# A change to a kernel

A Trainium2 kernel in raw Bass for eight cores. Each change is traced through the code before it is run; then its result is given, and at the end why.

## The inputs

From the reference program:

~~~python
kernel_name = 'mk_recurrent_d1_jaxref_2048_cbf732'
def setup_inputs(seed: int = 0):
    np.random.seed(seed)
    _w = jnp.asarray
    def _L0_attn_setup():
        import jax, jax.numpy as jnp
        import numpy as np
        D_MODEL = 2048
        NHEAD = 16
        LN_EPS = 1e-05
        key = jax.random.key(seed)
        ks = jax.random.split(key, 6)
        scale = 1.0 / np.sqrt(D_MODEL)
        return {'x': jax.random.normal(ks[0], (4, 4096, D_MODEL), dtype=jnp.float32), 'Wq': jax.random.normal(ks[1], (D_MODEL, D_MODEL), dtype=jnp.float32) * scale, 'Wv': jax.random.normal(ks[2], (D_MODEL, D_MODEL), dtype=jnp.float32) * scale, 'Wg': jax.random.normal(ks[3], (D_MODEL, D_MODEL), dtype=jnp.float32) * scale, 'Wo': jax.random.normal(ks[4], (D_MODEL, D_MODEL), dtype=jnp.float32) * scale, 'beta': jnp.full((NHEAD,), -0.2, dtype=jnp.float32), 'ln_g': jnp.ones((D_MODEL,), dtype=jnp.float32), 'ln_b': jnp.zeros((D_MODEL,), dtype=jnp.float32)}
    _L0_attn_in = _L0_attn_setup()
    def _L0_ffn_setup():
        import jax, jax.numpy as jnp
        import numpy as np
        DIM = 2048
        INNER = 4 * DIM
        EPS = 1e-05
        def simple_rms_norm(x):
            d = x.shape[-1]
            n = jnp.linalg.norm(x, axis=-1, keepdims=True)
            return x / jnp.maximum(n, 1e-12) * jnp.sqrt(jnp.asarray(d, x.dtype))
        def activation_quant(x):
            scale = 127.0 / jnp.clip(jnp.max(jnp.abs(x), axis=-1, keepdims=True), EPS)
            return jnp.clip(jnp.round(x * scale), -128, 127) / scale
        def weight_quant(w):
            scale = 1.0 / jnp.clip(jnp.mean(jnp.abs(w)), EPS)
            return jnp.clip(jnp.round(w * scale), -1, 1) / scale
        def ste(x, q):
            return x + jax.lax.stop_gradient(q - x)
        def bitlinear158(x, w):
            xn = simple_rms_norm(x)
            xq = ste(xn, activation_quant(xn))
            wq = ste(w, weight_quant(w))
            return jnp.einsum('bsi,oi->bso', xq, wq)
        key = jax.random.key(seed)
        k1, k2, k3 = jax.random.split(key, 3)
        x = jax.random.normal(k1, (4, 2048, DIM), dtype=jnp.float32)
        w1 = jax.random.normal(k2, (INNER, DIM), dtype=jnp.float32) * DIM ** (-0.5)
        w2 = jax.random.normal(k3, (DIM, INNER), dtype=jnp.float32) * INNER ** (-0.5)
        return {'x': x, 'w1': w1, 'w2': w2}
    _L0_ffn_in = _L0_ffn_setup()
    _d = {
        "L0_attn_x": _L0_attn_in["x"],
        "L0_attn_Wq": _L0_attn_in["Wq"],
        "L0_attn_Wv": _L0_attn_in["Wv"],
        "L0_attn_Wg": _L0_attn_in["Wg"],
        "L0_attn_Wo": _L0_attn_in["Wo"],
        "L0_attn_beta": _L0_attn_in["beta"],
        "L0_attn_ln_g": _L0_attn_in["ln_g"],
        "L0_attn_ln_b": _L0_attn_in["ln_b"],
        "L0_ffn_w1": _L0_ffn_in["w1"],
        "L0_ffn_w2": _L0_ffn_in["w2"],
    }
    _x0 = _d["L0_attn_x"]
    _d["L0_attn_x"] = jax.random.normal(jax.random.fold_in(jax.random.key(seed), 1), (2, 16384, 2048), dtype=_x0.dtype)
    del _x0
    return _d
~~~

## The kernel

This version passes the check below. Parts that the changes do not touch are left out, as marked.

~~~python
import numpy as np
import ml_dtypes
import concourse.bass as bass
import concourse.mybir as mybir
from concourse.bass_utils import run_bass_kernel_spmd
from contextlib import ExitStack
F32 = mybir.dt.float32
BF16 = mybir.dt.bfloat16
FP8 = mybir.dt.float8e4
I32 = mybir.dt.int32
AF = mybir.ActivationFunctionType
ALU = mybir.AluOpType
# ... lines 13 to 16 left out
TOK = 4096
# ... lines 18 to 21 left out
SQD = 45.254833995939045
# ... lines 23 to 29 stand in the diff
EARLY_AT = (0, 4, 10)
# ... lines 31 to 33 left out
        self.sem, self.n, self.table = sem, 0, table
    def up(self, *name, k=1):
        self.n += k
        if name:
            self.table[name] = self.n
        return k
    def mark(self, *name):
        self.table[name] = self.n
    def at(self, *name):
        return self.table.get(name, 1)
# ... lines 44 to 50 stand in the diff
    return [ABS_BASE[st] + g for g in share(ABS_SHARE[st], s)]
# ... lines 52 to 55 left out
    return [k for k in range(12, 25) if slot_step(k) == s]
# ... lines 57 to 62 stand in the diff
    return share(QUANT_SHARE[st], s)
def ring_attn(hf, st, c):
    return 64 * hf + 16 * st + c
# ... lines 66 to 83 left out
def quad_tile(qd, t):
    a, pz = divmod(qd, 2)
# ... lines 86 to 108 left out
def _program(nc, tables):
# ... lines 110 to 128 left out
    with ExitStack() as ctx:
        base = (nc.sbuf_base + 63) // 64 * 64
        spot = [0]
        def at(name, width, dtyp, off):
            return nc.alloc_sbuf_tensor_at(name, [128, width], dtyp, offset=base + off)
        OX, OY, ORING, OZ = 0, 65536, 131072, 147456
        OXT, OROW, OMACC, OBG, OQST, OP, OSM = 163840, 172032, 176128, 178176, 194560, 198656, 206848
        xn = at("xn", 32768, BF16, OX)
        y = at("y", 32768, BF16, OY)
        wr = [at(f"wr{i}", 2048, BF16, ORING + 4096 * i) for i in range(4)]
        sumy = at("sumy", 2048, F32, OZ)
        sumq = at("sumq", 2048, F32, OZ + 8192)
        xs = [at(f"xs{i}", 2048, F32, OZ + 8192 * i if i < 2 else OY + 8192 * (i - 2)) for i in range(4)]
        xt = [at(f"xt{i}", 512, F32, OXT + 2048 * i) for i in range(4)]
        xti = [at(f"xti{i}", 512, I32, OXT + 2048 * i) for i in range(4)]
        meanb = at("meanb", 512, F32, OROW)
        rsb = at("rsb", 512, F32, OROW + 2048)
        macc = [at("macc0", 512, F32, OMACC), at("macc1", 512, F32, OP + 4096)]
        bg = [at(f"bg{i}", 1024, F32, OBG + 4096 * i) for i in range(4)]
        bgi = [at(f"bgi{i}", 1024, I32, OBG + 4096 * i) for i in range(4)]
# ... lines 149 to 165 left out
        vt = [at(f"vt{i}", 512, F32, OX + 49152 + 2048 * i) for i in range(2)]
        sg = [at(f"sg{i}", 512, F32, OX + 53248 + 2048 * i) for i in range(2)]
        sin = [at(f"sin{i}", 512, BF16, OX + 57344 + 1024 * i) for i in range(4)]
# ... lines 169 to 175 left out
        sg4 = [at(f"sg4{i}", 512, F32, OX + 53248 + 2048 * i if i < 2 else OQST + 2048 * (i - 2)) for i in range(4)]
# ... lines 177 to 182 left out
        xres = [at(f"xres{i}", 512, F32, OP + 2048 * i) for i in range(4)]
# ... lines 184 to 218 left out
        BASE = [small(f"BASE{i}", 64, BF16) for i in range(2)]
        zsum = small("zsum", 8)
        cons = small("cons", 2)
        wcol = small("wcol", 8)
        fh = small("fh", 32)
        assert OSM + spot[0] <= 212800, spot[0]
        ps = [ctx.enter_context(nc.psum_tensor(f"ps{i}", [128, 512], F32)) for i in range(8)]
        def tally(name):
            return Tally(ctx.enter_context(nc.semaphore(name)), tables.setdefault(name, {}))
        T = tally("t_done")
        V = tally("v_done")
        S = tally("s_done")
# ... lines 231 to 234 left out
        P = tally("p_done")
        PF = [[tally(f"pref_loaded{h}{j}") for j in range(4)] for h in range(5)]
        BG = [tally(f"bg_loaded{i}") for i in range(4)]
# ... lines 238 to 241 left out
        XR = [tally(f"res_loaded{i}") for i in range(4)]
        SI = [tally(f"s_loaded{i}") for i in range(4)]
# ... lines 244 to 246 left out
        def xn_at(c, n):
            return xn[:, 2048 * c + 512 * n:2048 * c + 512 * n + 512]
        def y_at(c, n):
            return y[:, 2048 * c + 512 * n:2048 * c + 512 * n + 512]
        def tok(t, n):
            return t[:, 512 * n:512 * n + 512]
# ... lines 253 to 284 left out
        def sync(b):
            def load_x(n, m):
                i = 4 * n + m
                if n == 4 and m < 2:
                    b.wait_ge(V.sem, V.at("yg", 0, 63))
                elif i >= 4:
                    b.wait_ge(V.sem, V.at("xst", i - 4 if i < 6 else i - 2))
                r = 512 * n + 128 * m
                k = xs_at(i)
                b.dma_start(out=xs[k][:, :], in_=x_d[r:r + 128, :]).then_inc(XS[k].sem, XS[k].up("x", i, k=16))
# ... lines 295 to 309 stand in the diff
                if g < 4:
                    b.wait_ge(T.sem, T.at("pz", 22))
                elif g < 260:
# ... lines 313 to 315 left out
                b.dma_start(out=bg[g % 4][:, :], in_=bg_src(k)).then_inc(BG[g % 4].sem, BG[g % 4].up("bg", g, k=16))
# ... lines 317 to 337 left out
            for st in (GV, GG, GO):
                for s in range(64):
# ... lines 340 to 353 stand in the diff
                        load_pair(QUANT_BASE[st] + j)
                    if st == GO and s % 2 == 1:
# ... lines 356 to 359 left out
                b.wait_ge(T.sem, T.at("blk", r - 4))
# ... lines 361 to 393 left out
        def pool(b):
# ... lines 395 to 397 left out
                    b.wait_ge(T.sem, T.at("blk", r - 4))
                b.dma_start(out=wr[r % 4][:, :], in_=W_d[st][c]).then_inc(RG[r % 4].sem, RG[r % 4].up("w", r, k=16))
            def load_pref(g):
                old = home_before(g)
                if old >= 0:
                    b.wait_ge(T.sem, T.at("pz", old))
                elif PREF_HOME[g] == 4:
# ... lines 405 to 407 left out
                    b.dma_start(out=t[:, :], in_=xp_d[128 * i:128 * i + 128, :]).then_inc(sem.sem, sem.up("p", i, k=16))
# ... lines 409 to 415 stand in the diff
                if c == 0:
                    b.tensor_copy(tok(sumy, n), y_at(c, n)).then_inc(P.sem, P.up("sumy", hf, s))
                else:
                    b.wait_ge(P.sem, P.at("sumy", hf, s - 4))
                    b.tensor_tensor(tok(sumy, n), tok(sumy, n), y_at(c, n), ALU.add).then_inc(P.sem, P.up("sumy", hf, s))
# ... lines 421 to 424 left out
                    b.wait_ge(P.sem, P.at("sumq", hf, s - 4))
                b.tensor_tensor(tok(sumq, n), tok(sumq, n), sqt[s % 2][:, :], ALU.add).then_inc(P.sem, P.up("sumq", hf, s))
# ... lines 427 to 447 left out
            for k in range(16, 128):
                if k + 3 < 128:
                    load_w((k + 3) // 64, (k + 3) // 16 % 4, (k + 3) % 16)
                hf, st, c = k // 64, k // 16 % 4, k % 16
                if st == GV:
                    for s in range(4 * c, 4 * c + 4):
                        add_sum(hf, s)
# ... lines 455 to 460 stand in the diff
            for i in range(2):
                b.wait_ge(SS[i].sem, SS[i].at("s", 1, 14 + i))
            def load_xq(blk, c):
                i = 128 + 16 * blk + c
                b.wait_ge(V.sem, V.at("xqi", i - 4))
                b.wait_ge(S.sem, S.at("xq", i - 4))
                b.dma_start(out=xt[i % 4][:, :], in_=xT_d[blk, c]).then_inc(XP[i % 4].sem, XP[i % 4].up("xt", i, k=16))
# ... lines 468 to 478 left out
                        b.wait_ge(T.sem, T.at("up", 0, 63))
# ... lines 480 to 488 left out
            def load_units(blk, x):
                for j in range(4):
                    u = 4 * x + j
                    b.wait_ge(OS[j].sem, OS[j].n)
                    b.dma_start(out=two(xres[j][:, :]), in_=unit(xT_d, blk, u)).then_inc(XR[j].sem, XR[j].up("x", blk, u, k=16))
                    hi, th = QUADRANT[x]
                    oc, t0 = 8 * hi + 2 * j, 512 * (blk % 4) + 256 * th
                    b.dma_start(out=two(sin[j][:, :]), in_=s_d[blk // 4, oc:oc + 2, :, t0:t0 + 256].rearrange("o p t -> p o t")
# ... lines 497 to 508 stand in the diff
                b.dma_start(out=unit(out_d, blk, u), in_=two(xres[j][:, :])).then_inc(OS[j].sem, OS[j].up("o", blk, u, k=16))
# ... lines 510 to 518 left out
            for pz in range(4):
                for j in range(4):
                    oc = 4 * pz + j
# ... lines 522 to 524 left out
                    b.dma_start(out=sin[j][:, :], in_=s_d[0, oc, :, 0:512]).then_inc(SI[j].sem, SI[j].up("s", 0, oc, k=16))
                for qd in QUADS[pz]:
                    for i in range(5):
                        store_combo(qd, i)
# ... lines 529 to 535 stand in the diff
                    if blk == 1:
# ... lines 537 to 549 left out
        def vector(b):
            def own():
                b.wait_ge(V.sem, V.n)
# ... lines 553 to 555 left out
            def x_sub(n, m):
                i = 4 * n + m
                h = xs_at(i)
                b.wait_ge(XS[h].sem, XS[h].at("x", i))
                own()
                for k in range(4):
                    b.bn_stats(bst[:, 6 * k:6 * k + 6], xs[h][:, 512 * k:512 * k + 512]
                               ).then_inc(V.sem, V.up("xst", i))
                own()
                b.bn_aggr(mv[:, 2 * m:2 * m + 2], bst[:, :]).then_inc(V.sem, V.up())
                if m == 3:
                    own()
                    b.tensor_copy(MEAN[:, 4 * n:4 * n + 4], mv[:, 0:8:2]).then_inc(V.sem, V.up())
                    own()
                    b.tensor_copy(VAR[:, 4 * n:4 * n + 4], mv[:, 1:8:2]).then_inc(V.sem, V.up("xvar", n))
            def x_rows(n, banks):
                b.wait_ge(T.sem, T.at("bmean", n))
# ... lines 573 to 579 stand in the diff
            def x_max(n, c):
                i = 16 * n + c
                b.wait_ge(S.sem, S.at("xsq", i))
                own()
                acc = macc_of(n)
                if c == 0:
                    b.tensor_copy(acc[:, :], xsq[i % 2][:, :]).then_inc(V.sem, V.up("xmax", i))
                else:
                    b.tensor_tensor(acc[:, :], acc[:, :], xsq[i % 2][:, :], ALU.max).then_inc(V.sem, V.up("xmax", i))
            def x_chunk(n, c):
                i = 16 * n + c
                t = xt[i % 4]
                b.wait_ge(XT[i % 4].sem, XT[i % 4].at("xt", i))
                own()
# ... lines 594 to 604 stand in the diff
                own()
                b.reciprocal(f[:, 16:24], f[:, 8:16]).then_inc(V.sem, V.up())
                own()
                b.scalar_tensor_tensor(f[:, 16:24], f[:, 0:8], 0.5, f[:, 16:24], ALU.mult, ALU.mult).then_inc(V.sem, V.up())
                own()
                b.scalar_tensor_tensor(f[:, 8:16], f[:, 8:16], 0.5, f[:, 16:24], ALU.mult, ALU.add).then_inc(V.sem, V.up())
            def x_final(n, bank):
                cc = slice(4 * n, 4 * n + 4)
                b.wait_ge(T.sem, T.at("mtr", n))
                own()
                b.reduce_max(fx[:, 0:4], ps[bank][:, :].rearrange("p (m f) -> p m f", m=4), AX.X
                             ).then_inc(V.sem, V.up("xmx", n))
                b.tensor_tensor(fx[:, 4:8], RS[:, cc], RS[:, cc], ALU.mult).then_inc(V.sem, V.up())
                own()
                b.scalar_tensor_tensor(fx[:, 4:8], VAR[:, cc], float(D), fx[:, 4:8], ALU.mult, ALU.mult
                                       ).then_inc(V.sem, V.up())
                own()
                b.tensor_scalar(fx[:, 0:8], fx[:, 0:8], 1e-34, None, ALU.max).then_inc(V.sem, V.up("xn2", n))
                b.wait_ge(S.sem, S.at("xnrm", n))
                refine(fx)
                own()
                b.tensor_scalar(fx[:, 12:16], fx[:, 12:16], 1e-12, None, ALU.max).then_inc(V.sem, V.up())
                own()
                b.reciprocal(fx[:, 16:20], fx[:, 12:16]).then_inc(V.sem, V.up())
                own()
                b.tensor_scalar(fx[:, 16:20], fx[:, 16:20], SQD, None, ALU.mult).then_inc(V.sem, V.up())
                own()
                b.tensor_tensor(fx[:, 20:24], fx[:, 8:12], RS[:, cc], ALU.mult).then_inc(V.sem, V.up())
                own()
                b.tensor_tensor(fx[:, 20:24], fx[:, 20:24], fx[:, 16:20], ALU.mult).then_inc(V.sem, V.up())
                own()
                b.tensor_scalar(fx[:, 20:24], fx[:, 20:24], 1e-5, None, ALU.max).then_inc(V.sem, V.up())
                own()
                b.reciprocal(fx[:, 0:4], fx[:, 20:24]).then_inc(V.sem, V.up())
                b.tensor_scalar(E1[:, cc], fx[:, 20:24], 1.0 / 127.0, None, ALU.mult).then_inc(V.sem, V.up())
                own()
                b.scalar_tensor_tensor(fx[:, 0:4], fx[:, 16:20], 127.0, fx[:, 0:4], ALU.mult, ALU.mult
                                       ).then_inc(V.sem, V.up())
                own()
                b.tensor_tensor(AQ[:, cc], fx[:, 0:4], RS[:, cc], ALU.mult).then_inc(V.sem, V.up("xfin", n))
# ... lines 645 to 697 left out
                b.wait_ge(X.sem, X.at("xt", i))
# ... lines 699 to 701 left out
                b.tensor_tensor(xti[i % 4][:, :], xt[i % 4][:, :], rsb[:, :], ALU.mult).then_inc(V.sem, V.up("xqi", i))
# ... lines 703 to 726 left out
            b.wait_ge(T.sem, T.at("pz", 23))
# ... lines 728 to 740 left out
# ... lines 741 to 753 stand in the diff
            def quant_share(st, s, n=64):
                for j in (quant_steps(st, s) if n == 64 else share(QUANT_SHARE[st], s, n)):
                    quant_pair(QUANT_BASE[st] + j)
            for hf in range(2):
                if hf == 1:
                    b.wait_ge(S.sem, S.at("abs", 255))
                    own()
                    b.reduce_sum(wcol[:, 0:1], absw[:, 0:128], AX.X).then_inc(V.sem, V.up())
                    b.reduce_sum(wcol[:, 1:2], absw[:, 128:256], AX.X).then_inc(V.sem, V.up("wtot"))
                    b.wait_ge(T.sem, T.at("wtot"))
                    own()
# ... lines 765 to 771 stand in the diff
                            own()
                            b.tensor_scalar(E1[:, :], E1[:, :], wcol[:, 2:3], None, ALU.mult).then_inc(V.sem, V.up("e1"))
                        quant_share(Q, s)
                for s, (c, n) in enumerate(steps(hf, GV)):
# ... lines 776 to 779 left out
                    b.wait_ge(T.sem, T.at("mm", hf, GV, s))
# ... lines 781 to 798 left out
                b.wait_ge(P.sem, P.at("sumq", hf, 63))
                for n in range(4):
                    own()
                    b.tensor_tensor(nrmt[n % 2][:, :], tok(sumy, n), tok(sumy, n), ALU.mult).then_inc(V.sem, V.up())
                    b.wait_ge(T.sem, T.at("ymsq", hf, n))
                    own()
                    b.scalar_tensor_tensor(tok(sumq, n), ps[4 + n][:, :], 1.0 / D, nrmt[n % 2][:, :],
# ... lines 806 to 812 stand in the diff
                    b.wait_ge(V.sem, V.at("nrm2", hf, s))
                    b.scalar_tensor_tensor(y_at(c1, n1), nrmt[s % 2][:, :], lnb[:, c1:c1 + 1], gate[s % 4][:, :],
                                           ALU.add, ALU.mult).then_inc(V.sem, V.up("yg", hf, s))
                for s, (c, n) in enumerate(steps(hf, GG)):
                    own()
                    b.tensor_tensor(nrmt[s % 2][:, :], y_at(c, n), tok(sumy, n), ALU.subtract
                                    ).then_inc(V.sem, V.up("nrm1", hf, s))
# ... lines 820 to 825 stand in the diff
                        quant_share(GG, s)
# ... lines 827 to 844 stand in the diff
# ... lines 845 to 847 left out
                        quant_share(GO, s)
# ... lines 849 to 852 left out
                b.wait_ge(T.sem, T.at("up", blk, ic))
# ... lines 854 to 859 left out
            def up_stats(blk, ic):
# ... lines 861 to 871 left out
                elif blk > 0:
                    b.tensor_tensor(hsum[p][:, :], hsum[p][:, :], hsq[i % 2][:, :], ALU.add
                                    ).then_inc(V.sem, V.up("acc", blk, ic))
# ... lines 875 to 900 stand in the diff
# ... lines 901 to 919 left out
            def t_ops(blk, p, k0, k1):
                (ha, ta, sign), (hb, tb) = (T_PAIR[p][0] + (T_PAIR[p][2],)), T_PAIR[p][1]
                for kc in range(k0, k1):
# ... lines 923 to 926 left out
                        b.wait_ge(T.sem, T.at("blk", ring_down(blk, 8 * p0 + 2 * a0 + 1)))
                    b.tensor_tensor(t_at(t), h_at(blk, 32 * ha + kc)[:, 256 * ta:256 * ta + 256],
                                    h_at(blk, 32 * hb + kc)[:, 256 * tb:256 * tb + 256],
                                    ALU.add if sign > 0 else ALU.subtract).then_inc(V.sem, V.up("t", blk, p, kc))
            def part(t, i):
                return t[:, 512 * i:512 * i + 512]
# ... lines 933 to 939 stand in the diff
                b.tensor_tensor(two(vt[u % 2][:, :]), two(vt[u % 2][:, :]), e2_half(QUADRANT[u // 4][1]), ALU.mult
# ... lines 941 to 1069 left out
        def scalar(b):
            def own():
                b.wait_ge(S.sem, S.n)
# ... lines 1073 to 1078 left out
            def x_rs(n):
                b.wait_ge(V.sem, V.at("xvar", n))
                own()
                b.activation(lnv[:, :], VAR[:, 4 * n:4 * n + 4], AF.Ln, bias=eps).then_inc(S.sem, S.up())
                own()
                b.activation(RS[:, 4 * n:4 * n + 4], lnv[:, :], AF.Exp, scale=-0.5).then_inc(S.sem, S.up("xrs", n))
            def x_nrm(n):
                b.wait_ge(V.sem, V.at("xn2", n))
                b.activation(fx[:, 8:16], fx[:, 0:8], AF.Sqrt).then_inc(S.sem, S.up("xnrm", n))
            def x_sq(n, c):
                i = 16 * n + c
                b.wait_ge(V.sem, V.at("xc", i))
                if i >= 2:
                    b.wait_ge(V.sem, V.at("xmax", i - 2))
                b.activation(xsq[i % 2][:, :], xt[i % 4][:, :], AF.Square).then_inc(S.sem, S.up("xsq", i))
# ... lines 1094 to 1108 left out
            def pref_base(g):
# ... lines 1110 to 1112 left out
                    b.wait_ge(T.sem, T.at("pz", g - 2))
                for jj in range(4):
                    b.activation(BASE[p][:, 16 * jj:16 * jj + 16], expc[p][:, 16 * jj:16 * jj + 16], AF.Exp,
                                 bias=pbias[p][:, jj:jj + 1]).then_inc(S.sem, S.up("base", g))
# ... lines 1117 to 1123 left out
            def evac(hf, st, s, c, n, bank):
                b.wait_ge(T.sem, T.at("mm", hf, st, s))
                if st == Q:
                    if hf == 1 and s == 0:
                        b.wait_ge(T.sem, T.at("mm", 0, GO, 63))
# ... lines 1129 to 1135 left out
                else:
# ... lines 1137 to 1140 left out
                    b.activation(sst[c % 2][:, 512 * n:512 * n + 512], ps[bank][:, :], AF.Copy
                                 ).then_inc(S.sem, S.up("ev", hf, st, s))
            def absmean(st, s):
                for g in abs_share(st, s):
# ... lines 1145 to 1150 stand in the diff
                for c in range(16):
                    x_sq(n, c)
# ... lines 1153 to 1184 left out
            def q_conv(blk, c):
                i = 128 + 16 * blk + c
                b.wait_ge(V.sem, V.at("xqi", i))
                if blk < 2 and c == 0:
                    b.wait_ge(T.sem, T.at("mm", 1, GG, 63))
                b.activation(xq[blk % 2][:, 512 * c:512 * c + 512], xti[i % 4][:, :], AF.Copy
                             ).then_inc(S.sem, S.up("xq", i))
            for hf in range(2):
                if hf == 1:
                    for s, (c, n) in enumerate(steps(1, Q)):
# ... lines 1195 to 1200 stand in the diff
                        b.wait_ge(P.sem, P.at("sumq", hf, s - 2))
                    if hf == 1 and s < 2:
                        b.wait_ge(SS[1].sem, SS[1].at("s", 0, 15))
                    if c == 0:
                        b.activation(tok(sumq, n), y_at(c, n), AF.Square).then_inc(S.sem, S.up("ysq", hf, s))
                    else:
# ... lines 1207 to 1237 stand in the diff
                i = 64 * blk + ic
# ... lines 1239 to 1255 left out
                    square(blk, ic)
# ... lines 1257 to 1262 stand in the diff
                                q_conv(blk + 1, k)
# ... lines 1264 to 1289 left out
                for u in range(16):
# ... lines 1291 to 1303 stand in the diff
            b.wait_ge(V.sem, V.at("init"))
            def spread(bank, src, n):
                for m in range(4):
                    mm = b.matmul(ps[bank][:, 128 * m:128 * m + 128], wide(src[:, 4 * n + m:4 * n + m + 1]), ident[:, :],
                                  start=True, stop=True)
                return mm
            def x_rows(n, banks):
                b.wait_ge(S.sem, S.at("xrs", n))
                if n > 0:
                    b.wait_ge(V.sem, V.at("rsb", n - 1))
                spread(banks[0], MEAN, n).then_inc(T.sem, T.up("bmean", n))
                spread(banks[1], RS, n).then_inc(T.sem, T.up("brs", n))
            def x_maxes(n, bank):
                b.wait_ge(V.sem, V.at("xmax", 16 * n + 15))
                for m in range(4):
                    mm = b.matmul(ps[bank][:, 128 * m:128 * m + 128], macc_of(n)[:, 128 * m:128 * m + 128], ident[:, :],
                                  start=True, stop=True)
                mm.then_inc(T.sem, T.up("mtr", n))
            def pref_group(g):
                b.wait_ge(S.sem, S.at("base", g))
                for jj in range(4):
                    i = 4 * g + jj
                    for k in range(4):
                        mm = b.matmul(ps[4 + k][0:16, :], BASE[g % 2][:, 16 * jj:16 * jj + 16],
# ... lines 1328 to 1337 left out
                mm.then_inc(T.sem, T.up("mm", hf, st, s))
# ... lines 1339 to 1357 left out
                    b.wait_ge(P.sem, P.at("xn", 16 * n + 15))
# ... lines 1359 to 1375 left out
            for dc in range(16):
                mm = b.matmul(ps[7][:, 16 * dc:16 * dc + 16], zb[0:16, 128 * dc:128 * dc + 128], id16[0:16, :],
# ... lines 1378 to 1380 left out
            for hf in range(2):
                if hf == 1:
                    for s, (c, n) in enumerate(steps(1, Q)):
                        if s == 1:
                            b.wait_ge(V.sem, V.at("wtot"))
                            b.matmul(ps[4][:, 0:2], ones[:, :], wcol[:, 0:2], start=True, stop=True
                                     ).then_inc(T.sem, T.up("wtot"))
# ... lines 1388 to 1394 stand in the diff
                    if s >= 4:
                        b.wait_ge(V.sem, V.at("scan", hf, s - 4))
                    else:
                        b.wait_ge(S.sem, S.at("ev", hf, Q, 63))
                        b.wait_ge(V.sem, V.at("xmx", 3 if hf == 0 else 7))
                    if hf == 0 and n == 0:
# ... lines 1401 to 1403 left out
                        for dc in range(16):
                            mm = b.matmul(ps[4][:, c:c + 1], wr[r % 4][:, 128 * dc:128 * dc + 128],
                                          zT[:, 16 * dc + c:16 * dc + c + 1], start=(dc == 0), stop=(dc == 15))
                        mm.then_inc(T.sem, T.up("carry", c))
                    project(hf, GV, s, c, n, s % 4)
                for s, (c, n) in enumerate(steps(hf, GG)):
                    if s >= 4:
                        b.wait_ge(S.sem, S.at("ev", hf, GG, s - 4))
# ... lines 1412 to 1435 stand in the diff
                    if c == 0:
                        b.wait_ge(V.sem, V.at("yg", hf, 60 + n))
                    project(hf, GO, s, c, n, s % 4)
            def up(blk, ic):
                r = ring_up(blk, ic // 2)
                bank = up_bank(blk, ic)
                if ic >= EARLY + 4 or 4 <= ic < EARLY:
                    b.wait_ge(V.sem, V.at("u", blk, ic - 4))
                elif ic >= EARLY and blk == 0:
                    b.wait_ge(S.sem, S.at("ev", 1, GO, 60 + ic - EARLY))
                elif ic >= EARLY and blk == 1:
                    b.wait_ge(V.sem, V.at("v", 0, 8 + ic - EARLY))
                elif ic >= EARLY:
                    b.wait_ge(V.sem, V.at("sum", blk - 1, 8 + ic - EARLY))
                elif blk == 0:
                    b.wait_ge(V.sem, V.at("qrow", 1, 2))
                elif blk == 1:
                    b.wait_ge(V.sem, V.at("u", 0, EARLY - 4 + ic))
                elif blk == 2:
                    b.wait_ge(V.sem, V.at("qrow", 2, 2))
                else:
                    b.wait_ge(V.sem, V.at("u", blk - 1, 60 + ic))
                if ic % 2 == 0:
                    b.wait_ge(RF[r % 4].sem, RF[r % 4].at("w", r))
                if ic == 0:
                    b.wait_ge(S.sem, S.at("xq", 128 + 16 * blk + 15))
                for dc in range(16):
                    mm = b.matmul(ps[bank][:, :], wf[r % 4][:, 2048 * (ic % 2) + 128 * dc:2048 * (ic % 2) + 128 * dc + 128],
                                  xq[blk % 2][:, 512 * dc:512 * dc + 512], start=(dc == 0), stop=(dc == 15))
                mm.then_inc(T.sem, T.up("up", blk, ic))
                if ic % 2 == 1:
                    T.mark("blk", r)
# ... lines 1468 to 1503 left out
                        mm.then_inc(T.sem, T.up("blk", r))
# ... lines 1505 to 1556 left out
                            mm.then_inc(T.sem, T.up("blk", r))
# ... lines 1558 to 1594 left out
        xc = np.ascontiguousarray(x[seq, t0:t0 + TOK])
# ... lines 1596 to 1610 left out
~~~

## The check

Each version is built for the chip and then run in the instruction-level simulator with its race detector on. The run must end, and the outputs must be finite and agree with the reference within bounds. A version can fail by a data race, a semaphore race, a deadlock, NaN or inf, wrong values, a read of memory that it has not written, or a refusal by the build. The simulator fills memory that was never written with NaN and refuses most reads of bytes that still belong to an earlier tile.

## Change 1, to the kernel above

~~~diff
--- before.py
+++ after.py
@@ -23,7 +23,7 @@
 SQI = 90.50966799187809
 Q, GV, GG, GO = 0, 1, 2, 3
 ABS_SHARE = {0: 24, 1: 90, 2: 100, 3: 42}
-QUANT_SHARE = {0: 42, 1: 16, 2: 14, 3: 32, 4: 24}
+QUANT_SHARE = {0: 36, 1: 20, 2: 20, 3: 32, 4: 20}
 EARLY = 8
 NE = EARLY // 2
 SPLIT = 5
@@ -44,7 +44,7 @@
 def share(total, s, steps=64):
     return range(total * s // steps, total * (s + 1) // steps)
 ABS_BASE = {0: 0, 1: 24, 2: 114, 3: 214}
-QUANT_BASE = {0: 0, 1: 42, 2: 58, 3: 72, 4: 104}
+QUANT_BASE = {0: 0, 1: 36, 2: 56, 3: 76, 4: 108}
 def abs_share(st, s):
     if st == 0:
         return [ABS_BASE[0] + g for g in share(ABS_SHARE[0], s - 48, 16)] if s >= 48 else []
@@ -57,6 +57,10 @@
 def home_before(g):
     old = [i for i in range(g) if PREF_HOME[i] == PREF_HOME[g]]
     return old[-1] if old else -1
+def o0_step(i):
+    return 5 + i * 58 // 63
+def o0_chunks(s):
+    return [divmod(i + 64, 16) for i in range(64) if o0_step(i) == s]
 def quant_steps(st, s):
     if st == Q:
         return share(QUANT_SHARE[Q], s, 56) if s < 56 else []
@@ -295,15 +299,15 @@
             def load_xt(n, c):
                 i = 16 * n + c
                 if i >= 4:
-                    if i < 68:
-                        b.wait_ge(P.sem, P.at("xn", i - 4))
-                    else:
-                        b.wait_ge(V.sem, V.at("xn", i - 4))
+                    b.wait_ge(P.sem, P.at("xn", i - 4))
                     b.wait_ge(S.sem, S.at("xsq", i - 4))
                 b.dma_start(out=xt[i % 4][:, :], in_=xT_d[n, c]).then_inc(XT[i % 4].sem, XT[i % 4].up("xt", i, k=16))
             def load_xq(blk, c):
                 i = 128 + 16 * blk + c
-                b.wait_ge(V.sem, V.at("xn", i - 4) if i < 132 else V.at("xqi", i - 4))
+                if i < 132:
+                    b.wait_ge(P.sem, P.at("xn", i - 4))
+                else:
+                    b.wait_ge(V.sem, V.at("xqi", i - 4))
                 b.wait_ge(S.sem, S.at("xq", i - 4) if i >= 132 else S.at("xsq", i - 4))
                 b.dma_start(out=xt[i % 4][:, :], in_=xT_d[blk, c]).then_inc(XT[i % 4].sem, XT[i % 4].up("xt", i, k=16))
             def load_bg(g, k):
@@ -340,14 +344,14 @@
                     for g in abs_share(st, s):
                         load_bg(g, g)
                     if st == GO:
-                        n, r = 4 + s // 16, s % 16
                         if s < 4:
                             load_x(4, s)
-                        if n < 7 and r in (8, 10, 12, 14):
-                            load_x(n + 1, (r - 8) // 2)
-                        if r >= 8:
-                            load_xt(n, 2 * (r - 8))
-                            load_xt(n, 2 * (r - 8) + 1)
+                            load_xt(4, s)
+                        for n, c in o0_chunks(s):
+                            if (n, c) < (7, 12):
+                                load_xt(n + (c + 4) // 16, (c + 4) % 16)
+                            if n < 7 and c in (1, 2, 5, 8):
+                                load_x(n + 1, (1, 2, 5, 8).index(c))
             for st in range(4):
                 for s in range(64):
                     for j in quant_steps(st, s):
@@ -409,7 +413,9 @@
             def x_norm(n, c):
                 i = 16 * n + c
                 b.wait_ge(V.sem, V.at("xc", i))
-                b.tensor_tensor(xn_at(c, n), xt[i % 4][:, :], rsb[:, :], ALU.mult).then_inc(P.sem, P.up("xn", i))
+                if n >= 4 and c == 0:
+                    b.wait_ge(T.sem, T.at("mm", 0, GG, 60 + n - 4))
+                b.tensor_tensor(xn_at(c, n % 4), xt[i % 4][:, :], rsb[:, :], ALU.mult).then_inc(P.sem, P.up("xn", i))
             def add_sum(hf, s):
                 c, n = divmod(s, 4)
                 b.wait_ge(V.sem, V.at("y", hf, s))
@@ -455,6 +461,10 @@
                         if c > 0:
                             add_square(hf, s)
                 if st == GO:
+                    if hf == 0:
+                        for s in range(4 * c, 4 * c + 4):
+                            for xnn, xc in o0_chunks(s):
+                                x_norm(xnn, xc)
                     b.wait_ge(S.sem, S.at("ev", hf, GO, 4 * c + 3))
                     b.dma_start(out=s_d[hf, c], in_=sst[c % 2][:, :]
                                 ).then_inc(SS[c % 2].sem, SS[c % 2].up("s", hf, c, k=16))
@@ -497,12 +507,13 @@
                                 ).then_inc(SI[j].sem, SI[j].up("s", blk, u, k=16))
             def finish(blk, u):
                 j = u % 4
+                t = sg4[j if blk else j % 2]
                 b.wait_ge(S.sem, S.at("silu", blk, u))
                 b.wait_ge(SI[j].sem, SI[j].at("s", blk, u))
-                b.tensor_tensor(sg4[j][:, :], sg4[j][:, :], sin[j][:, :], ALU.mult).then_inc(P.sem, P.up("gs", blk, u))
+                b.tensor_tensor(t[:, :], t[:, :], sin[j][:, :], ALU.mult).then_inc(P.sem, P.up("gs", blk, u))
                 b.wait_ge(XR[j].sem, XR[j].at("x", blk, u))
                 b.wait_ge(P.sem, P.at("gs", blk, u))
-                b.tensor_tensor(xres[j][:, :], xres[j][:, :], sg4[j][:, :], ALU.add).then_inc(P.sem, P.up("fin", blk, u))
+                b.tensor_tensor(xres[j][:, :], xres[j][:, :], t[:, :], ALU.add).then_inc(P.sem, P.up("fin", blk, u))
             def store_unit(blk, u):
                 j = u % 4
                 b.wait_ge(P.sem, P.at("fin", blk, u))
@@ -529,7 +540,8 @@
                     load_quad(qd + 1)
                 for j in range(4):
                     oc = 4 * pz + j
-                    b.wait_ge(V.sem, V.at("out", 0, oc))
+                    finish(0, oc)
+                    b.wait_ge(P.sem, P.at("fin", 0, oc))
                     b.dma_start(out=out_d[0, oc], in_=xres[j][:, :]).then_inc(OS[j].sem, OS[j].up("o", 0, oc, k=16))
             for blk in range(1, 8):
                 for ic in range(EARLY, 64):
@@ -573,7 +585,7 @@
                 own()
                 b.tensor_copy(meanb[:, :], ps[banks[0]][:, :]).then_inc(V.sem, V.up("meanb", n))
                 b.wait_ge(T.sem, T.at("brs", n))
-                if 0 < n <= 4:
+                if n > 0:
                     b.wait_ge(P.sem, P.at("xn", 16 * n - 1))
                 own()
                 b.tensor_copy(rsb[:, :], ps[banks[1]][:, :]).then_inc(V.sem, V.up("rsb", n))
@@ -594,11 +606,6 @@
                 b.tensor_tensor(t[:, :], t[:, :], meanb[:, :], ALU.subtract).then_inc(V.sem, V.up("xc", i))
                 if c > 0:
                     x_max(n, c - 1)
-                if n >= 4:
-                    if c == 0:
-                        b.wait_ge(T.sem, T.at("mm", 0, GG, 60 + n - 4))
-                    b.wait_ge(V.sem, V.at("xc", i))
-                    b.tensor_tensor(xn_at(c, n % 4), t[:, :], rsb[:, :], ALU.mult).then_inc(V.sem, V.up("xn", i))
                 if c == 15:
                     x_max(n, c)
             def refine(f):
@@ -741,13 +748,9 @@
             def quant_pair(j):
                 for hh in range(2):
                     g = 256 + 2 * j + hh
-                    b.wait_ge(BG[g % 4].sem, BG[g % 4].at("bg", g))
-                    col = wcol[:, 4:5] if j < 64 else wcol[:, 5:6]
-                    own()
-                    b.tensor_scalar(bgi[g % 4][:, :], bg[g % 4][:, :], col, None, ALU.mult).then_inc(V.sem, V.up())
+                    b.wait_ge(S.sem, S.at("qs", g))
                     if hh == 0 and j >= 2:
                         b.wait_ge(QS[j % 2].sem, QS[j % 2].at("q", j - 2))
-                    own()
                     b.tensor_scalar(qst[j % 2][:, 1024 * hh:1024 * hh + 1024], bgi[g % 4][:, :], 1.0, -1.0,
                                     ALU.min, ALU.max, saturate=False).then_inc(V.sem, V.up("qf", g))
                 V.mark("quant", j)
@@ -765,7 +768,7 @@
                     b.tensor_scalar(wcol[:, 2:4], ps[4][:, 0:2], 1.0 / (INNER * D), 1e-5, ALU.mult, ALU.max
                                     ).then_inc(V.sem, V.up("wmean"))
                     own()
-                    b.reciprocal(wcol[:, 4:6], wcol[:, 2:4]).then_inc(V.sem, V.up())
+                    b.reciprocal(wcol[:, 4:6], wcol[:, 2:4]).then_inc(V.sem, V.up("wscale"))
                     for s in range(64):
                         if s == 4:
                             x_final(7, 5)
@@ -806,7 +809,6 @@
                                            ALU.mult, ALU.subtract).then_inc(V.sem, V.up())
                     own()
                     b.tensor_scalar(tok(sumq, n), tok(sumq, n), 0.0, None, ALU.max).then_inc(V.sem, V.up("yvar", hf, n))
-                b.wait_ge(S.sem, S.at("yrs", hf))
                 def gated(s):
                     c1, n1 = divmod(s, 4)
                     b.wait_ge(S.sem, S.at("ev", hf, GG, s))
@@ -820,6 +822,8 @@
                     if s > 0:
                         gated(s - 1)
                     b.wait_ge(V.sem, V.at("nrm1", hf, s))
+                    if s < 4:
+                        b.wait_ge(S.sem, S.at("yrs", hf, s))
                     b.scalar_tensor_tensor(nrmt[s % 2][:, :], nrmt[s % 2][:, :], lng[:, c:c + 1], tok(sumq, n),
                                            ALU.mult, ALU.mult).then_inc(V.sem, V.up("nrm2", hf, s))
                     if hf == 1:
@@ -827,18 +831,16 @@
                 gated(63)
                 for s in range(64):
                     if hf == 0:
-                        n, r = 4 + s // 16, s % 16
                         if s < 4:
                             x_sub(4, s)
-                        if r == 3 and n > 4:
-                            x_final(n - 1, 5)
-                        if r == 7:
-                            x_rows(n, (6, 7))
-                        if r >= 8:
-                            x_chunk(n, 2 * (r - 8))
-                            x_chunk(n, 2 * (r - 8) + 1)
-                        if n < 7 and r in (9, 11, 13, 15):
-                            x_sub(n + 1, (r - 9) // 2)
+                        for n, c in o0_chunks(s):
+                            if c == 0:
+                                x_rows(n, (6, 7))
+                            x_chunk(n, c)
+                            if n > 4 and c == 3:
+                                x_final(n - 1, 5)
+                            if n < 7 and c in (1, 4, 7, 10):
+                                x_sub(n + 1, (1, 4, 7, 10).index(c))
                     else:
                         if s in (3, 36):
                             q_rows(s // 32, (5, 6, 7))
@@ -875,26 +877,13 @@
             def down_evac(blk, pz):
                 def scale(j):
                     b.wait_ge(T.sem, T.at("down", blk, pz))
+                    if 4 * pz + j >= 2:
+                        b.wait_ge(S.sem, S.at("silu", blk, 4 * pz + j - 2))
                     own()
                     b.tensor_tensor(vt[j % 2][:, :], ps[4 * (pz % 2) + j][:, :], e2b[:, :], ALU.mult
                                     ).then_inc(V.sem, V.up("v", blk, 4 * pz + j))
-                def finish(j):
-                    oc = 4 * pz + j
-                    b.wait_ge(S.sem, S.at("silu", blk, oc))
-                    b.wait_ge(SI[j].sem, SI[j].at("s", blk, oc))
-                    b.tensor_tensor(sg[j % 2][:, :], sg[j % 2][:, :], sin[j][:, :], ALU.mult).then_inc(V.sem, V.up())
-                    b.wait_ge(XR[j].sem, XR[j].at("x", blk, oc))
-                    own()
-                    b.tensor_tensor(xres[j][:, :], xres[j][:, :], sg[j % 2][:, :], ALU.add
-                                    ).then_inc(V.sem, V.up("out", blk, oc))
-                scale(0)
-                scale(1)
-                finish(0)
-                scale(2)
-                finish(1)
-                scale(3)
-                finish(2)
-                finish(3)
+                for j in range(4):
+                    scale(j)
             def combo(qd, piece):
                 i, q = divmod(piece, 4)
                 k = (5 * qd + i) % 4
@@ -933,7 +922,7 @@
             def out_unit(blk, u, x, y):
                 if u >= 2:
                     b.wait_ge(S.sem, S.at("silu", blk, u - 2))
-                elif blk > 1:
+                else:
                     b.wait_ge(S.sem, S.at("silu", blk - 1, 14 + u))
                 b.tensor_tensor(vt[u % 2][:, :], x, y, ALU.add).then_inc(V.sem, V.up("sum", blk, u))
                 b.wait_ge(V.sem, V.at("sum", blk, u))
@@ -1145,6 +1134,15 @@
                     b.wait_ge(BG[g % 4].sem, BG[g % 4].at("bg", g))
                     b.activation(bg[g % 4][:, :], bg[g % 4][:, :], AF.Abs, accum_out=absw[:, g:g + 1]
                                  ).then_inc(S.sem, S.up("abs", g))
+            def quant_scale(st, s, n=64):
+                for j in (quant_steps(st, s) if n == 64 else share(QUANT_SHARE[st], s, n)):
+                    j += QUANT_BASE[st]
+                    for g in (256 + 2 * j, 257 + 2 * j):
+                        b.wait_ge(BG[g % 4].sem, BG[g % 4].at("bg", g))
+                        if g == 256:
+                            b.wait_ge(V.sem, V.at("wscale"))
+                        b.activation(bgi[g % 4][:, :], bg[g % 4][:, :], AF.Copy,
+                                     scale=wcol[:, 4:5] if j < 64 else wcol[:, 5:6]).then_inc(S.sem, S.up("qs", g))
             order = q0_steps()
             x_rs(0)
             for n in range(4):
@@ -1195,6 +1193,10 @@
                         if s == 4:
                             x_nrm(7)
                         evac(1, Q, s, c, n, s % 4)
+                        if s > 0:
+                            quant_scale(Q, s - 1)
+                        if s == 63:
+                            quant_scale(Q, 63)
                 for s, (c, n) in enumerate(steps(hf, GV)):
                     b.wait_ge(V.sem, V.at("y", hf, s))
                     if s >= 6:
@@ -1207,31 +1209,37 @@
                         b.activation(sqt[s % 2][:, :], y_at(c, n), AF.Square).then_inc(S.sem, S.up("ysq", hf, s))
                     if hf == 0:
                         absmean(GV, s)
+                    else:
+                        quant_scale(GV, s)
                 for s, (c, n) in enumerate(steps(hf, GG)):
                     evac(hf, GG, s, c, n, s % 4)
                     if s == 3:
-                        b.wait_ge(V.sem, V.at("yvar", hf, 3))
-                        b.activation(sumq[:, :], sumq[:, :], AF.Ln, bias=eps).then_inc(S.sem, S.up())
-                        own()
-                        b.activation(sumq[:, :], sumq[:, :], AF.Exp, scale=-0.5).then_inc(S.sem, S.up("yrs", hf))
+                        for k in range(4):
+                            b.wait_ge(V.sem, V.at("yvar", hf, k))
+                            b.activation(tok(sumq, k), tok(sumq, k), AF.Ln, bias=eps).then_inc(S.sem, S.up())
+                            own()
+                            b.activation(tok(sumq, k), tok(sumq, k), AF.Exp, scale=-0.5).then_inc(S.sem, S.up("yrs", hf, k))
                     if hf == 0:
                         absmean(GG, s)
+                    else:
+                        quant_scale(GG, s)
                 for s, (c, n) in enumerate(steps(hf, GO)):
-                    if hf == 0:
-                        xnn, r = 4 + s // 16, s % 16
-                        if r == 3 and xnn > 4:
-                            x_nrm(xnn - 1)
-                        if r == 5:
-                            x_rs(xnn)
-                        if r >= 8:
-                            x_sq(xnn, 2 * (r - 8))
-                            x_sq(xnn, 2 * (r - 8) + 1)
                     evac(hf, GO, s, c, n, s % 4)
                     if hf == 0:
+                        if s == 4:
+                            x_rs(4)
+                        for xnn, xc in o0_chunks(s):
+                            x_sq(xnn, xc)
+                            if xnn > 4 and xc == 3:
+                                x_nrm(xnn - 1)
+                            if xnn < 7 and xc == 11:
+                                x_rs(xnn + 1)
                         absmean(GO, s)
-                    elif s % 2 == 1 and s > 3:
-                        k = (s - 5) // 2
-                        q_conv(k // 16, k % 16)
+                    else:
+                        if s % 2 == 1 and s > 3:
+                            k = (s - 5) // 2
+                            q_conv(k // 16, k % 16)
+                        quant_scale(GO, s)
             for k in (30, 31):
                 q_conv(1, k % 16)
             def square(blk, ic):
@@ -1257,6 +1265,8 @@
             for blk in range(8):
                 for ic in range(EARLY if blk else 0, 64):
                     up_act(blk, ic)
+                    if blk == 0 and ic % 2 == 1:
+                        quant_scale(4, ic // 2, 32)
                     if 1 <= blk < 7:
                         for k in range(16):
                             if q_step(blk, k) == ic:
@@ -1291,13 +1301,13 @@
                     b.wait_ge(V.sem, V.at("v", blk, u))
                     if blk == 0:
                         if u >= 2:
-                            b.wait_ge(V.sem, V.at("out", 0, u - 2))
+                            b.wait_ge(P.sem, P.at("fin", 0, u - 2))
                         b.activation(sg[u % 2][:, :], vt[u % 2][:, :], AF.Silu).then_inc(S.sem, S.up("silu", 0, u))
                     else:
                         if u >= 4:
                             b.wait_ge(P.sem, P.at("fin", blk, u - 4))
-                        elif blk > 1:
-                            b.wait_ge(P.sem, P.at("fin", blk - 1, 12 + u))
+                        else:
+                            b.wait_ge(P.sem, P.at("fin", blk - 1, 12 + u if blk > 1 else 15))
                         b.activation(sg4[u % 4][:, :], vt[u % 2][:, :], AF.Silu).then_inc(S.sem, S.up("silu", blk, u))
         def tensor(b):
             b.wait_ge(CL.sem, CL.at("all"))
@@ -1388,7 +1398,7 @@
                         if s == 3:
                             x_maxes(7, 5)
                         b.wait_ge(S.sem, S.at("ev", 1, Q, s - 4) if s >= 4 else S.at("ev", 0, GO, 60 + s))
-                        b.wait_ge(V.sem, V.at("xn", 16 * (4 + n) + 15))
+                        b.wait_ge(P.sem, P.at("xn", 16 * (4 + n) + 15))
                         project(1, Q, s, c, n, s % 4)
                 for s, (c, n) in enumerate(steps(hf, GV)):
                     r = ring_attn(hf, GV, c)
@@ -1412,24 +1422,26 @@
                     else:
                         b.wait_ge(V.sem, V.at("scan", hf, 60 + s))
                     project(hf, GG, s, c, n, s % 4)
-                    if s == 3:
-                        b.wait_ge(P.sem, P.at("sumy", hf, 63))
+                    if s == 2:
                         for k in range(4):
+                            b.wait_ge(P.sem, P.at("sumy", hf, 60 + k))
                             b.matmul(ps[4 + k][:, :], ones[:, :], tok(sumy, k), start=True, stop=True
                                      ).then_inc(T.sem, T.up("ymean", hf, k))
-                    if s == 4:
-                        b.wait_ge(P.sem, P.at("sumq", hf, 63))
+                    if s == 3:
                         for k in range(4):
+                            b.wait_ge(P.sem, P.at("sumq", hf, 60 + k))
                             b.wait_ge(V.sem, V.at("ymean", hf, k))
                             b.matmul(ps[4 + k][:, :], ones[:, :], tok(sumq, k), start=True, stop=True
                                      ).then_inc(T.sem, T.up("ymsq", hf, k))
                 for s, (c, n) in enumerate(steps(hf, GO)):
                     if hf == 0:
-                        xnn, r = 4 + s // 16, s % 16
-                        if r == 2 and xnn > 4:
-                            x_maxes(xnn - 1, 5)
-                        if r == 7:
-                            x_rows(xnn, (6, 7))
+                        if s == 5:
+                            x_rows(4, (6, 7))
+                        for xnn, xc in o0_chunks(s):
+                            if xnn > 4 and xc == 2:
+                                x_maxes(xnn - 1, 5)
+                            if xnn < 7 and xc == 15:
+                                x_rows(xnn + 1, (6, 7))
                     elif s in (2, 34):
                         q_rows(s // 32, (5, 6, 7))
                     b.wait_ge(S.sem, S.at("ev", hf, GO, s - 4) if s >= 4 else S.at("ev", hf, GG, 60 + s))
~~~

### Trace

1. The hunks in order.
- `QUANT_SHARE`, `QUANT_BASE`: new pair counts 36/20/20/32/20 and bases 0/36/56/76/108.
- `o0_step`, `o0_chunks`: spread chunks (4..7, 0..15) over GO steps 5..63.
- Sync `load_xt`, `load_xq`: wait on P "xn" instead of V. Sync GO loop: new places for `load_x` and `load_xt`.
- Pool `x_norm`: now also n >= 4, writing `xn_at(c, n % 4)`. Pool GO loop calls it.
- Pool `finish`: serves blk 0 with `sg4[j % 2]`; the blk 0 store waits on "fin".
- Vector: `rsb` wait for every n > 0; n >= 4 normalisation dropped; `quant_pair` loses its multiply and waits on S "qs"; "wscale" named; "yrs" split in four; GO chunk order; `down_evac` only scales; `out_unit` waits for blk 1 too.
- Scalar: new `quant_scale`, called in hf 1 Q, GV, GG, GO and in blk 0; "yrs" per k; GO chunk order; Silu waits on "fin".
- Tensor: hf 1 Q waits on P "xn"; ymean at s == 2, ymsq at s == 3; `x_rows`/`x_maxes` by chunk.

2. Totals: 36+20+20+32+20 = 128, as 42+16+14+32+24 = 128 before. Bases: 36, 56, 76, 108 are the running sums. The index arithmetic closes.

3. Chunk schedule. `5 + i * 58 // 63` gives 5 at i = 0, 5 + 28 = 33 at i = 31, and 63 at i = 63. Sync loads i = 64..67 in steps 0..3, then chunk i + 4 when chunk i is handled. `(n, c) < (7, 12)` stops at (7, 15). Is a slot of `xt` overwritten early? `load_xt` waits on P "xn" i-4 and S "xsq" i-4, the two readers. That closes it.

4. `rsb` and xn. Vector rewrites `rsb` after `b.wait_ge(P.sem, P.at("xn", 16 * n - 1))`, so Pool has finished the old one. Pool writes xn columns of token group n % 4 after mm (0, GG, 60 + n - 4), the last GG matmul on that group. Tensor's hf 1 Q waits on P "xn" 16*(4+n)+15, a count that includes every earlier Pool increment. Ordered.

5. Do the GO steps of hf 0 form a cycle? `x_rows(n+1)` on Tensor at c = 15 needs "xrs", which Scalar issues at c = 11, at least three steps earlier. `x_maxes` at c = 2 needs "xmax" of chunk 15, three chunks and at least two steps earlier. The `x_sub` calls at c = 1, 4, 7, 10 follow loads at c = 1, 2, 5, 8. Pool's `x_norm` calls for steps 4c..4c+3 precede its wait on ev (0, GO, 4c+3). Scalar reaches that evac after chunks of steps up to 4c+2 only. No cycle there.

6. The quantisation split. Scalar computes `bgi` from `bg` in place with `scale=wcol[:, 4:5]` and increments "qs"; Vector waits `S.at("qs", g)` and clamps into `qst`. `wcol` is guarded for g = 256 by "wscale", and later Scalar work follows it. `bg` and `bgi` share addresses, and Scalar waits for the load. The sync wait before loads from g = 260 on is on a left-out line. The Trainium skill does not say how ScalarE rounds a float to int32.

7. Can the new Vector-on-Scalar wait close a loop in hf 1 Q? The two streams must be set side by side.
Vector:
`for s in range(64):` / `if s == 4: x_final(7, 5)` / ... / `quant_share(Q, s)`.
Scalar:
`if s == 4: x_nrm(7)` / `evac(1, Q, s, c, n, s % 4)` / `if s > 0: quant_scale(Q, s - 1)`.
Scalar thus runs one step late: the pairs of Vector step s are scaled at Scalar step s + 1, after that step's `evac`.

8. Which pairs fall in the first steps? `quant_steps(Q, s)` is `share(36, s, 56)`:
- s = 0: range(0, 0), empty.
- s = 1: range(0, 72 // 56 = 1), pair 0.
- s = 2: range(1, 108 // 56 = 1), empty.
- s = 3: range(1, 144 // 56 = 2), pair 1.
- s = 4: range(2, 180 // 56 = 3), pair 2.
Pair 0: Vector at s = 1 waits for "qs" 256 and 257, issued by Scalar at its s = 2. That evac needs only Tensor, so pair 0 passes.

9. Pair 1: g = 256 + 2 = 258 and 259. Vector at s = 3 executes `b.wait_ge(S.sem, S.at("qs", 258))`. The increment is in `quant_scale(Q, 3)`, which Scalar calls at s = 4, after `x_nrm(7)`.
`x_nrm(7)` begins with `b.wait_ge(V.sem, V.at("xn2", 7))`. That mark is made inside `x_final(7, 5)`, which Vector reaches at s = 4, after `quant_share(Q, 3)`.
So Vector at s = 3 waits for Scalar past `x_nrm(7)`, and Scalar at s = 4 waits for Vector past s = 3.

10. Could another increment release either wait? Each semaphore is a running count raised only by its own engine's instructions in program order. S reaches the "qs" 258 value only after instructions that follow `x_nrm(7)`. V reaches the "xn2" value only after `qf` of 258 and 259. The skill's overview gives each engine its own instruction stream, so an engine stopped at a wait does not reach its later calls. Was it closed before? The old `quant_pair` multiplied on Vector itself and waited only on the load, on QS and, by `own()`, on Vector's own count, so Vector reached `x_final(7, 5)` without Scalar. The cycle is new and holds on every schedule.

11. Remaining places. Splitting "yrs": `nrm2` at s < 4 waits `S.at("yrs", hf, s)`, and token group n = s there. Tensor at s = 2 waits on sumy 60+k before banks 4..7, and at s = 3 on "ymean" before rewriting each bank. `down_evac` rewrites `vt[j % 2]` after "silu" two back. In blk 0 Silu rewrites `sg[u % 2]` after "fin" u - 2. For blk 1 the Silu wait on "fin" (0, 15) covers both. These close.

12. Weighing: steps 3, 4, 5 and 11 give ordered accesses. Steps 7 to 10 give a certain mutual wait between Vector at hf 1 Q step 3 (pair 1) and Scalar at step 4 (`x_nrm(7)`). Tensor then stalls too, as evac 4 never comes. No output of the second half can be finished, and no earlier fault is established. The expected result is a deadlock.

Verdict before the run: it deadlocks (chance of passing: 3 in 100).

### Result

The version failed with a data race.

~~~text
RaceCondition: Single-core race (core 0)
WRITE(macc0_65) without proper synchronization with prior op READ(macc0_65) which is PE instruction #4137, but this WRITE is only synchronized with PE instructions through #4120.
Prior Instruction I-36901 :  PE Matmult out=[dt.float32@ps5_set:[[512, 128], [1, 128]]] in=[dt.float32@identsb_170_set:[[128, 128], [1, 128]], dt.float32@macc0_65_set:[[512, 128], [1, 128]]] start_tensor_calc=True stop_tensor_calc=True tile_size=(128, 128) tile_position=(0, 0) 
Current Instruction I-9542 : DVE TensorCopy out=[dt.float32@macc0_65_set:[[512, 128], [1, 512]]] in=[dt.float32@xsq0_95_set:[[512, 128], [1, 512]]]  update:S[v_done]++1
~~~

## Trying a fix

The WRITE of macc0_65 is the DVE TensorCopy in x_max at c == 0; the unsynchronised READ is PE #4137, a matmul of x_maxes into ps5. DVE has waited on PE only through #4120. The change lets Vector reach x_max(n, 0), inside x_chunk(n, 1), before x_final(n - 1, 5) at c == 3 waits for "mtr"; Tensor reads the old group only at c == 2. For n = 5 these are GO steps 20, 23 and 21. Previously x_final at r == 3 preceded every chunk of the next group. The left-out macc_of likely gives neighbouring late groups the same buffer. The copy needs mtr n - 1 itself, which keeps the new chunk spread. Trace steps 7 to 10 also establish a later mutual wait: x_nrm(7) stands before quant_scale(Q, 3), so it moves behind that call.

~~~diff
--- before.py
+++ after.py
@@ -596,4 +596,6 @@
                 acc = macc_of(n)
                 if c == 0:
+                    if n > 4:
+                        b.wait_ge(T.sem, T.at("mtr", n - 1))
                     b.tensor_copy(acc[:, :], xsq[i % 2][:, :]).then_inc(V.sem, V.up("xmax", i))
                 else:
@@ -1191,9 +1193,9 @@
                 if hf == 1:
                     for s, (c, n) in enumerate(steps(1, Q)):
-                        if s == 4:
-                            x_nrm(7)
                         evac(1, Q, s, c, n, s % 4)
                         if s > 0:
                             quant_scale(Q, s - 1)
+                        if s == 4:
+                            x_nrm(7)
                         if s == 63:
                             quant_scale(Q, 63)
~~~

The four reads end before the copy. Their x_maxes needs only xmax of the previous group and earlier Tensor steps, whose evacuations precede the waiting chunk, so the wait closes no loop. Scalar now raises qs 258 and 259 before x_nrm(7), letting Vector reach x_final(7, 5). No count or space changes. The remaining risk lies in left-out waits around the quantisation loads, the blk 0 output loads and the blk 0 up steps. Chance of passing: 72 in 100.

The patched version read memory that it had not written, or went out of bounds.

~~~text
RuntimeError: Attempt to read data for sbuf tensor sg40_148 (id: 111) accessed memory that's potentially conflicting with
  - sg0_129 (line 137, 
~~~

### A second try, on top of the first

The run shows the first fault gone: core execution passed the mtr race and the trace's mutual wait at x_nrm(7), and a third fault that they hid now shows. The message, cut after its first entry, says that a read through sg40_148 meets bytes belonging to sg0_129. Both sg[0] and sg4[0] are placed at OX + 53248; sg[1] and sg4[1] share OX + 55296 in the same way. In block 0 Scalar writes the Silu result as sg[u % 2], but the changed Pool finish takes t = sg4[j if blk else j % 2] and reads it there. The old Vector finish read sg itself. The address and values agree, but the simulator refuses bytes last written as another tensor. Block 0 must use sg[j % 2] in finish; later blocks write and read sg4, so they stay. That one selection mends both slots and both uses of t.

~~~diff
--- before.py
+++ after.py
@@ -508,5 +508,5 @@
             def finish(blk, u):
                 j = u % 4
-                t = sg4[j if blk else j % 2]
+                t = sg4[j] if blk else sg[j % 2]
                 b.wait_ge(S.sem, S.at("silu", blk, u))
                 b.wait_ge(SI[j].sem, SI[j].at("s", blk, u))
~~~

Silu, the product and the sum in block 0 now name one tensor, and u % 2 equals j % 2 because j is u % 4. Shapes, addresses, waits and counts stay as they are. Block 1 writes sg4 in full before reading it, after fin (0, 15). A risk remains in the left-out Pool loads before the block 0 finishes and in the left-out order of Vector's combos around down_evac. Chance of passing: 77 in 100.

The patched version passed the check.

The runs confirm that the `mtr` wait, the moved `x_nrm(7)` and the `sg` selection pass together, though not on a chip; neither hunk of the first try was run alone. The set cures the race, and Vector gives up running ahead of `x_maxes` there. Moving `x_maxes` to chunk 0 is another place to mend, by way of Scalar's `evac` wait ahead of `x_sq`. In the first cause "20, 23 and 21" should read 20, 22 and 21: 5 + 19 * 58 // 63 = 22. That `macc_of` gives neighbouring groups one buffer was a guess about left-out lines; the message agrees with it, since it names macc0 on both sides and a matmul into ps5.

## Why change 1 failed

A write must be ordered after a prior read of the same bytes; the message states this rule. Before the change, these lines were protected by the "mtr" wait in `x_final(n - 1, 5)`, which came ahead of every chunk of group n. The Trainium skill's big-picture page calls unsynchronised concurrent access a real hazard, so a chip could take the new block's values into the old maxima.

The second rule is that two engines must not each wait for an increment that the other issues only later; steps 7 to 10 of the trace apply it to `x_nrm(7)`.

The third is the simulator's: it refused a read through one tensor name where the bytes were held under another. `sg` and `sg4` have the same address and data type in the two shared slots, so that refusal concerned names, and the values and order would have been the same on a chip. The second try's hunk therefore only quiets the check; the race is cured by the first try's `mtr` wait.

The trace in hindsight. Step 5 tested the moved calls for cycles and did not ask who overwrites `macc` next. The printed `x_chunk` calls `x_max(n, c - 1)`, so chunk 1 already brings that write. Step 12's "no earlier fault is established" rested on that gap.

Steps 7 to 10 hold on recount: pair 1 falls at s = 3, and Scalar's `x_nrm(7)` precedes its scaling. The patched version puts `x_nrm(7)` after `quant_scale(Q, 3)`, and its run ended without a deadlock.

In step 11 the order of the Silu rewrite of `sg[u % 2]` after "fin" u - 2 holds. The order was not the whole question there: Pool's `finish` read those bytes as `sg4`, and the first try's run was refused for it. Step 1 had noted "`sg4[j % 2]`" for blk 0 without setting it beside the tensor that Scalar writes.

To carry over. When a reschedule moves a wait-carrying call past the next block's first write, list every buffer that wait protected and recompute the step of its last read and next overwrite. Checking the moved loops for cycles alone does not cover this. Where work moves to another engine, also check, for the simulator's sake, that it reads each buffer through the tensor under which it was written.
